# Attention pair schedule: order of the value products in the shared outer slots, and the vector engine's ordering when it refills the score tile

A Trainium2 kernel in raw Bass, reviewed for correctness before it was run.

## The reference

~~~python
import numpy as np
import jax
import jax.numpy as jnp
def _softmax(x, axis=-1):
    return jax.nn.softmax(x, axis=axis)
def _gelu(x):
    return jax.nn.gelu(x, approximate=True)
def _silu(x):
    return jax.nn.silu(x)
def _sigmoid(x):
    return jax.nn.sigmoid(x)
def _layernorm(x, axis=-1, eps=1e-05):
    m = jnp.mean(x, axis=axis, keepdims=True)
    v = jnp.var(x, axis=axis, keepdims=True)
    return (x - m) / jnp.sqrt(v + eps)
def _scatter_add(tgt, idx, src, axis=0):
    return tgt.at[idx].add(src)
def _segment_sum(src, seg, n):
    return jax.ops.segment_sum(src, seg, n)
kernel_name = 'mk_prb_d2_jaxref_r8_a6a3e3'
def setup_inputs(seed: int=0):
    np.random.seed(seed)
    _w = jnp.asarray
    def _L0_attn_setup():
        import jax, jax.numpy as jnp
        import numpy as np
        N_STATE = 64
        SEQ_L = 512
        BATCH, HCH = (16, 64)
        DT_MIN, DT_MAX = (0.001, 0.1)
        def _make_DPLR_HiPPO(N):
            P = np.sqrt(1 + 2 * np.arange(N))
            A = P[:, None] * P[None, :]
            A = np.tril(A) - np.diag(np.arange(N))
            nhippo = -A
            p = 0.5 * np.sqrt(2 * np.arange(1, N + 1) + 1.0)
            q = 2 * p
            S = nhippo + p[:, None] * q[None, :]
            Lambda, V = np.linalg.eig(S)
            Vc = V.conj().T
            p_t = Vc @ p
            q_t = Vc @ q.conj()
            return (Lambda, p_t, q_t, Vc)
        def _ri(z):
            return np.stack([z.real, z.imag], axis=-1).astype(np.float32)
        def _cplx(x_ri):
            return x_ri[..., 0] + 1j * x_ri[..., 1]
        def _s4_kernel(Lambda, p, q, B, Ct, step, L):
            Omega = jnp.exp(-2j * jnp.pi * (jnp.arange(L) / L))
            g = 2.0 / step * ((1.0 - Omega) / (1.0 + Omega))
            c = 2.0 / (1.0 + Omega)
            denom = g[:, None] - Lambda[None, :]
            cauchy = lambda v: (v[None, :] / denom).sum(-1)
            k00 = cauchy(Ct.conj() * B)
            k01 = cauchy(Ct.conj() * p)
            k10 = cauchy(q.conj() * B)
            k11 = cauchy(q.conj() * p)
            at_roots = c * (k00 - k01 * (1.0 / (1.0 + k11)) * k10)
            return jnp.fft.ifft(at_roots, L).real
        key = jax.random.key(seed)
        k_u, k_ct, k_b, k_d, k_ls = jax.random.split(key, 5)
        Lambda, p, q, Vc = _make_DPLR_HiPPO(N_STATE)
        u = jax.random.normal(k_u, (BATCH, HCH, SEQ_L), dtype=jnp.float32)
        Ct_ri = jax.random.normal(k_ct, (1, N_STATE, 2), dtype=jnp.float32) / np.sqrt(N_STATE)
        Bp = jax.random.normal(k_b, (N_STATE, 1), dtype=jnp.float32) / np.sqrt(N_STATE)
        D = jax.random.uniform(k_d, (1,), dtype=jnp.float32)
        log_step = jax.random.uniform(k_ls, (1,), dtype=jnp.float32, minval=np.log(DT_MIN), maxval=np.log(DT_MAX))
        return {'u': u, 'Lambda_ri': jnp.asarray(_ri(Lambda)), 'p_ri': jnp.asarray(_ri(p)), 'q_ri': jnp.asarray(_ri(q)), 'Vc_ri': jnp.asarray(_ri(Vc)), 'Ct_ri': Ct_ri, 'Bp': Bp, 'D': D, 'log_step': log_step}
    _L0_attn_in = _L0_attn_setup()
    def _L0_ffn_setup():
        import jax, jax.numpy as jnp
        import numpy as np
        D_MODEL = 512
        D_FF = 1376
        key = jax.random.key(seed)
        k1, k2, k3, k4 = jax.random.split(key, 4)
        x = jax.random.normal(k1, (2, 256, D_MODEL), dtype=jnp.float32)
        W_gate = jax.random.normal(k2, (D_FF, D_MODEL), dtype=jnp.float32) * D_MODEL ** (-0.5)
        W_up = jax.random.normal(k3, (D_FF, D_MODEL), dtype=jnp.float32) * D_MODEL ** (-0.5)
        W_down = jax.random.normal(k4, (D_MODEL, D_FF), dtype=jnp.float32) * D_FF ** (-0.5)
        return {'x': x, 'W_gate': W_gate, 'W_up': W_up, 'W_down': W_down}
    _L0_ffn_in = _L0_ffn_setup()
    def _L1_attn_setup():
        import jax, jax.numpy as jnp
        import numpy as np
        H = 32
        DN = 128
        DR = 64
        DV = 128
        DQ = DN + DR
        HID = 512
        NEG_INF = -1e+30
        key = jax.random.key(seed)
        k0, k1, k2, k3 = jax.random.split(key, 4)
        B, S = (4, 128)
        hidden_states = jax.random.normal(k0, (B, S, HID), dtype=jnp.float32)
        wq = jax.random.normal(k1, (HID, H * DQ), dtype=jnp.float32) * 0.02
        wkv = jax.random.normal(k2, (HID, H * (DN + DV) + DR), dtype=jnp.float32) * 0.02
        wo = jax.random.normal(k3, (H * DV, HID), dtype=jnp.float32) * 0.02
        return {'hidden_states': hidden_states, 'wq': wq, 'wkv': wkv, 'wo': wo}
    _L1_attn_in = _L1_attn_setup()
    def _L1_ffn_setup():
        import jax, jax.numpy as jnp
        import numpy as np
        B, S, D, O, E, R = (4, 256, 512, 512, 8, 16)
        SCALING = 32.0 / 16.0
        MAX_THRESHOLD = 0.125
        key = jax.random.key(seed)
        ks = jax.random.split(key, 8)
        return {'x': jax.random.normal(ks[0], (B, S, D), jnp.float32), 'W_base': jax.random.normal(ks[1], (O, D), jnp.float32) * (1.0 / np.sqrt(D)), 'b_base': jax.random.normal(ks[2], (O,), jnp.float32) * 0.02, 'W_gate': jax.random.normal(ks[3], (E, D), jnp.float32) * (1.0 / np.sqrt(D)), 'W_thr': jax.random.normal(ks[4], (D,), jnp.float32) * (1.0 / np.sqrt(D)), 'b_thr': jax.random.normal(ks[5], (1,), jnp.float32) * 0.02, 'A_w': jax.random.normal(ks[6], (E, R, D), jnp.float32) * (1.0 / np.sqrt(D)), 'B_w': jax.random.normal(ks[7], (E, O, R), jnp.float32) * (1.0 / np.sqrt(R))}
    _L1_ffn_in = _L1_ffn_setup()
    _d = {'L0_attn_u': _L0_attn_in['u'], 'L0_attn_Lambda_ri': _L0_attn_in['Lambda_ri'], 'L0_attn_p_ri': _L0_attn_in['p_ri'], 'L0_attn_q_ri': _L0_attn_in['q_ri'], 'L0_attn_Vc_ri': _L0_attn_in['Vc_ri'], 'L0_attn_Ct_ri': _L0_attn_in['Ct_ri'], 'L0_attn_Bp': _L0_attn_in['Bp'], 'L0_attn_D': _L0_attn_in['D'], 'L0_attn_log_step': _L0_attn_in['log_step'], 'L0_ffn_W_gate': _L0_ffn_in['W_gate'], 'L0_ffn_W_up': _L0_ffn_in['W_up'], 'L0_ffn_W_down': _L0_ffn_in['W_down'], 'L1_attn_wq': _L1_attn_in['wq'], 'L1_attn_wkv': _L1_attn_in['wkv'], 'L1_attn_wo': _L1_attn_in['wo'], 'L1_ffn_W_base': _L1_ffn_in['W_base'], 'L1_ffn_b_base': _L1_ffn_in['b_base'], 'L1_ffn_W_gate': _L1_ffn_in['W_gate'], 'L1_ffn_W_thr': _L1_ffn_in['W_thr'], 'L1_ffn_b_thr': _L1_ffn_in['b_thr'], 'L1_ffn_A_w': _L1_ffn_in['A_w'], 'L1_ffn_B_w': _L1_ffn_in['B_w']}
    _x0 = _d['L0_attn_u']
    _d['L0_attn_u'] = jax.random.normal(jax.random.fold_in(jax.random.key(seed), 1), (4, 256, 512), dtype=_x0.dtype)
    del _x0
    return _d
def reference(L0_attn_u, L0_attn_Lambda_ri, L0_attn_p_ri, L0_attn_q_ri, L0_attn_Vc_ri, L0_attn_Ct_ri, L0_attn_Bp, L0_attn_D, L0_attn_log_step, L0_ffn_W_gate, L0_ffn_W_up, L0_ffn_W_down, L1_attn_wq, L1_attn_wkv, L1_attn_wo, L1_ffn_W_base, L1_ffn_b_base, L1_ffn_W_gate, L1_ffn_W_thr, L1_ffn_b_thr, L1_ffn_A_w, L1_ffn_B_w):
    def _L0_attn_ref(u, Lambda_ri, p_ri, q_ri, Vc_ri, Ct_ri, Bp, D, log_step):
        import jax, jax.numpy as jnp
        import numpy as np
        N_STATE = 64
        SEQ_L = 512
        BATCH, HCH = (16, 64)
        DT_MIN, DT_MAX = (0.001, 0.1)
        def _make_DPLR_HiPPO(N):
            P = np.sqrt(1 + 2 * np.arange(N))
            A = P[:, None] * P[None, :]
            A = np.tril(A) - np.diag(np.arange(N))
            nhippo = -A
            p = 0.5 * np.sqrt(2 * np.arange(1, N + 1) + 1.0)
            q = 2 * p
            S = nhippo + p[:, None] * q[None, :]
            Lambda, V = np.linalg.eig(S)
            Vc = V.conj().T
            p_t = Vc @ p
            q_t = Vc @ q.conj()
            return (Lambda, p_t, q_t, Vc)
        def _ri(z):
            return np.stack([z.real, z.imag], axis=-1).astype(np.float32)
        def _cplx(x_ri):
            return x_ri[..., 0] + 1j * x_ri[..., 1]
        def _s4_kernel(Lambda, p, q, B, Ct, step, L):
            Omega = jnp.exp(-2j * jnp.pi * (jnp.arange(L) / L))
            g = 2.0 / step * ((1.0 - Omega) / (1.0 + Omega))
            c = 2.0 / (1.0 + Omega)
            denom = g[:, None] - Lambda[None, :]
            cauchy = lambda v: (v[None, :] / denom).sum(-1)
            k00 = cauchy(Ct.conj() * B)
            k01 = cauchy(Ct.conj() * p)
            k10 = cauchy(q.conj() * B)
            k11 = cauchy(q.conj() * p)
            at_roots = c * (k00 - k01 * (1.0 / (1.0 + k11)) * k10)
            return jnp.fft.ifft(at_roots, L).real
        L = u.shape[-1]
        Lambda = _cplx(Lambda_ri)
        p = _cplx(p_ri)
        q = _cplx(q_ri)
        Vc = _cplx(Vc_ri)
        Ct = _cplx(Ct_ri).reshape(-1)
        B = (Vc @ Bp.astype(Vc.dtype)).reshape(-1)
        step = jnp.exp(log_step)[0]
        K = _s4_kernel(Lambda, p, q, B, Ct, step, L).astype(u.dtype)
        n = 2 * L
        y = jnp.fft.irfft(jnp.fft.rfft(u, n=n) * jnp.fft.rfft(K, n=n), n=n)[..., :L]
        return y + D[0] * u
    def _L0_ffn_ref(x, W_gate, W_up, W_down):
        import jax, jax.numpy as jnp
        import numpy as np
        D_MODEL = 512
        D_FF = 1376
        out_shape = x.shape[:-1] + (W_down.shape[0],)
        xf = x.reshape(-1, x.shape[-1])
        up = jnp.einsum('td,fd->tf', xf, W_up)
        gate = jax.nn.silu(jnp.einsum('td,fd->tf', xf, W_gate))
        h = gate * up
        y = jnp.einsum('tf,df->td', h, W_down)
        return y.reshape(out_shape)
    def _L1_attn_ref(hidden_states, wq, wkv, wo):
        import jax, jax.numpy as jnp
        import numpy as np
        H = 32
        DN = 128
        DR = 64
        DV = 128
        DQ = DN + DR
        HID = 512
        NEG_INF = -1e+30
        B, S, D = hidden_states.shape
        q = jnp.einsum('bsd,de->bse', hidden_states, wq).reshape(B, S, H, DQ)
        kv = jnp.einsum('bsd,de->bse', hidden_states, wkv)
        k = kv[..., :H * DN].reshape(B, S, H, DN)
        v = kv[..., H * DN:H * (DN + DV)].reshape(B, S, H, DV)
        scale = DQ ** (-0.5)
        scores = jnp.einsum('bqhd,bkhd->bhqk', q[..., :DN], k) * scale
        causal = jnp.tril(jnp.ones((S, S), dtype=bool))
        scores = jnp.where(causal[None, None], scores, NEG_INF)
        probs = jax.nn.softmax(scores, axis=-1)
        attn = jnp.einsum('bhqk,bkhd->bqhd', probs, v).reshape(B, S, H * DV)
        return jnp.einsum('bse,ed->bsd', attn, wo)
    def _L1_ffn_ref(x, W_base, b_base, W_gate, W_thr, b_thr, A_w, B_w):
        import jax, jax.numpy as jnp
        import numpy as np
        B, S, D, O, E, R = (4, 256, 512, 512, 8, 16)
        SCALING = 32.0 / 16.0
        MAX_THRESHOLD = 0.125
        base = jnp.einsum('bsd,od->bso', x, W_base) + b_base
        xf = x.reshape(-1, D)
        gate = jax.nn.softmax(xf @ W_gate.T, axis=-1)
        thr = jax.nn.sigmoid(xf @ W_thr + b_thr[0]) * MAX_THRESHOLD
        adapted = gate - thr[:, None]
        selected = (adapted >= 0).astype(x.dtype)
        w = adapted * selected
        wsum = jnp.sum(w, axis=-1, keepdims=True)
        wsum = jnp.where(wsum == 0, jnp.ones_like(wsum), wsum)
        w = w / wsum
        h = jnp.einsum('nd,erd->ner', xf, A_w)
        moe = jnp.einsum('ner,ne,eor->no', h, w, B_w) * SCALING
        return base + moe.reshape(base.shape)
    x = L0_attn_u
    xn = _layernorm(x, axis=-1)
    x = x + _L0_attn_ref(xn, L0_attn_Lambda_ri, L0_attn_p_ri, L0_attn_q_ri, L0_attn_Vc_ri, L0_attn_Ct_ri, L0_attn_Bp, L0_attn_D, L0_attn_log_step) + _L0_ffn_ref(xn, L0_ffn_W_gate, L0_ffn_W_up, L0_ffn_W_down)
    xn = _layernorm(x, axis=-1)
    x = x + _L1_attn_ref(xn, L1_attn_wq, L1_attn_wkv, L1_attn_wo) + _L1_ffn_ref(xn, L1_ffn_W_base, L1_ffn_b_base, L1_ffn_W_gate, L1_ffn_W_thr, L1_ffn_b_thr, L1_ffn_A_w, L1_ffn_B_w)
    return x
_drawn_inputs = setup_inputs
def setup_inputs(seed=0):
    import zlib
    import numpy as np
    out = dict(_drawn_inputs(seed))
    spreads = {}
    factors = {'L0_attn_Lambda_ri': 8.0,
     'L0_attn_p_ri': 8.0,
     'L0_attn_q_ri': 8.0,
     'L0_attn_Vc_ri': 8.0,
     'L0_attn_Ct_ri': 8.0,
     'L0_attn_Bp': 8.0,
     'L1_attn_wq': 8.0,
     'L1_ffn_b_base': 6.463}
    for name, (base, spread) in spreads.items():
        noise = np.random.default_rng([zlib.crc32(name.encode()), seed]).standard_normal(out[name].shape)
        drawn = base * np.exp(spread * noise) if base else spread * noise
        out[name] = jnp.asarray(drawn.astype(out[name].dtype))
    for name, factor in factors.items():
        out[name] = (out[name] * factor).astype(out[name].dtype)
    return out
~~~

## The kernel before

This version failed with a data race:

~~~text
RaceCondition: Single-core race (core 0)
WRITE(prob) without proper synchronization with prior op READ(prob) which is DVE instruction #437, but this WRITE is only synchronized with DVE instructions through #436.
Prior Instruction I-4585 : DVE StreamTranspose wait:S[norm_done]>=7 out=[dt.float32@probT_set:[[384, 128], [1, 384]]] in=[dt.float32@prob_set:[[384, 128], [32, 4], [128, 3], [1, 32]]]  update:S[block_turned]++1
Current Instruction I-4592 : DVE TENSOR_TENSOR_REDUCE_ADD_MIN out=[dt.float32@prob_set:[[384, 128], [1, 128]], dt.float32@top_set+2:[[4, 128], [1, 1]]] in=[dt.float32@banks_set+2560:[[4096, 128], [1, 128]], dt.float32@mask_set+128:[[256, 128], [1, 128]], 300000000000000000000000000000000000000, -0.009021097956087902] isa_opcode=174 verify=True op_name=TENSOR_TENSOR_REDUCE_ADD_MIN rd1_en=True subdim=0 shape=CustomDveShape.TTSS imm2=0.0 row=1 perf_max=0 stateful=False 
~~~

Parts that the change does not touch are left out, as marked.

~~~python
from contextlib import ExitStack
import concourse.bass as bass
from concourse import mybir
P = 128
F32 = mybir.dt.float32
F32R = mybir.dt.float32r
ALU = mybir.AluOpType
ACT = mybir.ActivationFunctionType
AX_X = mybir.AxisListType.X
BATCH, SEQ, DM = 4, 256, 512
TOK = BATCH * SEQ
NT = TOK // P
KD = DM // P
HALF = TOK // 2
TH = NT // 2
FF = 1376
NF = (FF + P - 1) // P
NS = 64
ND = 3
PAIR_TILES = 2 * ND
FT = KD // 2
HEADS, DH = 32, 128
QK_SCALE = float(192) ** -0.5
GH = 4
NG = HEADS // GH
PAIRS = GH * BATCH
PAIRED = 2
K_UNIT = 8.0
NE, RANK = 8, 16
ER = NE * RANK
WC = DM + ER + NE + 2
CUT = 384
LINE = 512
EPS = 1e-5
NEG = -1e30
MAX_THRESHOLD, SCALING = 0.125, 2.0
P1, P6, P2, P7, P4, P5, P3 = range(7)
NP = 7
EVACUATED = P2, P4, P5, P3
U2, C11, C11_LO, U3, C21, C21_LO, U4, C22, C22_LO, C12, C12_LO = range(1, 12)
NM = 11
LAST_VALUES = P1, P6, P2, P3
LAST_MIXES = {U2: 1, C11: 2, C11_LO: 3, C12: 4, C12_LO: 5}
FIRST_BOUNCED, LAST_BOUNCED = 6, 10
def with_pairs(slots, by_pe):
    steps = []
    for p, fill in enumerate(slots):
        turned = [p - 1] if p - 1 in by_pe else []
        landed = [p - 2] if p - 2 not in by_pe else []
        steps += [("S", p)]
        if not landed and p % 2 and p > 1:
            steps += [("E", p - 2)]
        steps += [("T", n) for n in turned] + [("H", n) for n in landed]
        if not landed:
            steps += [("U", n) for n in turned]
        steps += [("X", p)]
        made = 0
        for at, step in enumerate(fill):
            steps.append(step)
            made += step[0] in "PQW"
            if at == 0:
                steps += [("R", p)]
            if at == 1 and p not in by_pe:
                steps += [("Z", p)]
            if step[0] in "PQW" and made == 2 and landed:
                steps += [("O", p - 2)]
            if step[0] in "PQW" and made == 3 and landed and p % 2:
                steps += [("E", p - 2)]
        if made < 3 and landed and p % 2:
            steps += [("E", p - 2)]
        if landed:
            steps += [("U", n) for n in turned]
        steps += [("O", n) for n in turned]
    return steps
AHEAD_V = range(BATCH)
HALF_D = DM // 2
MIDDLE_SLOTS = [
    [("L", 0, P5), ("P", 0, P3), ("P", 1, P1), ("L", 0, P3), ("W", 0, 0), ("W", 0, 1)],
    [("P", 1, P6), ("W", 0, 2), ("P", 1, P2), ("W", 0, 3)],
    [("L", 1, P2), ("P", 1, P7), ("W", 0, 4), ("P", 1, P4), ("W", 0, 5)],
    [("L", 1, P4), ("P", 1, P5), ("W", 0, 6), ("L", 1, P5), ("W", 0, 7), ("K", 3), ("D", 2), ("D", 3)],
    [("P", 1, P3), ("Q", 0, P1), ("L", 1, P3), ("Q", 0, P6)],
    [("Q", 0, P2), ("P", 2, P1), ("M", 0, P2), ("Q", 0, P7)]]
FIRST_SLOTS = [
    [("L", 0, P5), ("P", 0, P3), ("P", 1, P1), ("L", 0, P3)],
    [("P", 1, P6), ("P", 1, P2)],
    [("L", 1, P2), ("P", 1, P7), ("Q", 0, P1), ("P", 1, P4)],
    [("L", 1, P4), ("P", 1, P5), ("Q", 0, P6), ("L", 1, P5)],
    [("P", 1, P3), ("Q", 0, P2), ("L", 1, P3)],
    [("M", 0, P2), ("P", 2, P1), ("Q", 0, P7)]]
OUTER_SLOTS = [
    [("P", 2, P6), ("Q", 0, P4), ("P", 2, P2), ("M", 0, P4), ("D", 4), ("D", 5), ("K", 4)],
    [("L", 2, P2), ("P", 2, P7), ("P", 2, P4), ("L", 2, P4), ("P", 2, P5), ("W", 1, 0)],
    [("L", 2, P5), ("P", 2, P3), ("W", 1, 1), ("Q", 0, P5), ("L", 2, P3), ("Q", 0, P3)],
    [("M", 0, P5), ("Q", 1, P1), ("M", 0, P3), ("P", 3, P1), ("Q", 1, P6), ("W", 1, 2)],
    [("Q", 1, P2), ("P", 3, P6), ("M", 1, P2), ("Q", 1, P7), ("W", 1, 3), ("K", 5)],
    [("P", 3, P2), ("Q", 1, P4), ("L", 3, P2), ("P", 3, P7), ("M", 1, P4), ("P", 3, P4), ("W", 1, 4), ("L", 3, P4)],
    [("Q", 1, P5), ("W", 1, 5), ("P", 3, P5), ("M", 1, P5), ("Q", 1, P3), ("L", 3, P5)],
    [("M", 1, P3), ("P", 3, P3), ("W", 1, 6), ("L", 3, P3), ("W", 1, 7), ("D", 6), ("D", 7)],
    [("P", 4, P1), ("P", 4, P6), ("P", 4, P2)],
    [("L", 4, P2), ("P", 4, P7), ("P", 4, P4), ("L", 4, P4), ("P", 4, P5)]]
LAST_SLOTS = MIDDLE_SLOTS[0:5] + [
    [("Q", 0, P2), ("P", 2, P1), ("M", 0, P2), ("Q", 0, P3)],
    [("P", 2, P6), ("M", 0, P3), ("P", 2, P2), ("L", 2, P2), ("P", 2, P7), ("D", 4), ("D", 5)],
    [("P", 2, P4), ("Q", 1, P1), ("L", 2, P4), ("Q", 1, P6)],
    [("Q", 1, P2), ("P", 2, P5), ("M", 1, P2), ("Q", 1, P3), ("L", 2, P5)],
    [("M", 1, P3), ("P", 2, P3), ("P", 3, P1), ("L", 2, P3), ("P", 3, P6)],
    [("P", 3, P2), ("W", 1, 0), ("L", 3, P2), ("P", 3, P7), ("P", 3, P4)],
    [("L", 3, P4), ("P", 3, P5), ("W", 1, 1)],
    [("L", 3, P5), ("P", 3, P3), ("W", 1, 2)],
    [("L", 3, P3), ("W", 1, 3), ("W", 1, 4)],
    [("W", 1, 5), ("W", 1, 6)],
    [("W", 1, 7), ("W", 2, 0)]]
FIRST = [("D", 0), ("D", 1), ("K", 2), ("K", 3), ("D", 2), ("D", 3)] + with_pairs(
    FIRST_SLOTS + OUTER_SLOTS, range(-2, FIRST_BOUNCED))
FIRST = [step for step in FIRST if step[1] >= 0]
MIDDLE = [("D", 0), ("D", 1), ("K", 2)] + with_pairs(MIDDLE_SLOTS + OUTER_SLOTS, ())
LAST = [("D", 0), ("D", 1), ("K", 2)] + with_pairs(LAST_SLOTS, range(LAST_BOUNCED, PAIRS)) + [
    ("T", 15), ("U", 15), ("W", 2, 1), ("W", 2, 2), ("O", 15), ("E", 15)] + [
    ("W", 2, t) for t in range(TH - 1, NT - 1)] + [
    ("W", 2, NT - 1, slice(0, HALF_D)), ("W", 2, NT - 1, slice(HALF_D, DM))]
def by_tensor(steps, n):
    return steps is FIRST and n < FIRST_BOUNCED or steps is LAST and n >= LAST_BOUNCED
def adds(steps):
    return [s for s in steps if s[0] == "W"]
def is_long(step):
    return step[0] == "P" and step[2] in EVACUATED or step[0] == "Q" and step[2] in (P4, P5, P3)
def turns(steps, long):
    if long:
        before = [("P", 0, P2), ("P", 0, P4), ("P", 0, P5)] if steps is FIRST else [("P", 0, P4), ("P", 0, P5)]
    elif steps is FIRST:
        before = [("V", b) for b in AHEAD_V] + [("P", 0, i) for i in (P1, P6, P7)]
    else:
        before = [("P", 0, i) for i in (P1, P6, P7)]
    return len(before), before + [s for s in steps if s[0] in "PQW" and is_long(s) == long]
HEAD_BEGIN, HEAD_END = ["scale", "S1", P1, "S3", "S2", P6], [P2, "S4", P7, P4, P5, P3]
def forms(h, *parts):
    return [("form", h, part) for part in parts]
def value_forms(c, *parts):
    return [("wv", c, part) for part in parts]
WO = [("wo", r, h) for r in range(2) for h in range(PAIRED)]
NEXT_HEADS = forms(4, "scale", "S1", P1, "S3", "S2", P6)
SPLITS = (
    value_forms(1, "V1", "V24") + forms(1, P4, P5) + value_forms(1, "VS1", "VS3", "VS2", "V67") + forms(1, P3)
    + value_forms(1, "VS4", "V35") + forms(2, *HEAD_BEGIN) + forms(2, P2, "S4", P7, P4) + WO[0:2] + forms(2, P5, P3)
    + forms(3, *HEAD_BEGIN) + forms(3, P2) + value_forms(0, "V1") + forms(3, "S4", P7, P4, P5, P3)
    + value_forms(0, "V24", "VS1", "VS3", "VS2") + forms(4, *HEAD_BEGIN) + value_forms(0, "V67")
    + forms(4, P2, "S4", P7, P4) + value_forms(0, "VS4", "V35") + forms(4, P5, P3)
    + forms(5, *HEAD_BEGIN[:-1]) + WO[2:4] + forms(5, P6, P2, "S4", P7))
LAST_SPLITS = [task for task in SPLITS if task[0] == "form" and task[1] < GH or task[0] == "wv" and task[1] == 1
               or task[0] == "wo"]
AHEAD_SPLITS = (
    value_forms(0, "V1", "V24", "VS1", "VS3", "VS2") + [("v", 0, None), ("v", 1, None)] + forms(1, *HEAD_BEGIN)
    + [("v", 2, None), ("v", 3, None)] + value_forms(0, "V67", "VS4", "V35") + forms(1, P2, "S4", P7))
PIECES = [("wv", 1, 0), ("wv", 1, 1)] + WO[0:2] + [("wv", 0, 0), ("wv", 0, 1)] + WO[2:4]
LAST_PIECES = PIECES[0:2] + WO
AHEAD_PIECES = 4
RING = 2
WARM_UP = 24, 5
TOEP_AFTER = 6
BLOCKS = 4
def matmul3(nc, out, w_hi, w_lo, x_hi, x_lo, first, last):
    nc.tensor.matmul(out, w_hi, x_hi, start=first, stop=False)
    nc.tensor.matmul(out, w_hi, x_lo, start=False, stop=False)
    return nc.tensor.matmul(out, w_lo, x_hi, start=False, stop=last)
def as_f32(ap):
    return ap.bitcast(F32)
def layer0(nc, sem, shared, ins, ffn_sb, token_sb, expert_sb, small_sb, mix_sb):
    acc, xT_hi, xT_lo, ident, ident_dram, banks, y_done = shared
    (x, w_gu, w_down, lam, p_ri, q_ri, ct, vc, bp, d_skip, log_step, om_rows, om_cols, tables,
     w_comb, b_base, b_thr, w_expb) = ins
    G, D = 0, 4
    (hT_hi, hT_lo, hF, gu_stage, form_hi, form_lo, s1, work, sums, wd_hi, wd_lo, wd_stage, toep_hi, toep_lo, tab,
     gu_hi, gu_lo, mixed_f, silu_d) = ffn_sb
    tF_hi, tF_lo, xT_last = token_sb
    wc_hi, wc_lo, wb_hi, wb_lo, s4, *hwT = expert_sb
    vcs, bps, omc, cs, A, sm, ex, exi, bb, vv, dsk, st, mv, ln, gt = small_sb
    mixed, tT_hi, tT_lo, b1, mixed_ready = mix_sb
    xh = hF
    cos_t = tab[:, 0:FT * DM].rearrange("p (t l) -> p t l", t=FT)
    sin_t = tab[:, FT * DM:2 * FT * DM].rearrange("p (t l) -> p t l", t=FT)
    wc_stage = tab[:, 0:KD * WC].rearrange("p (k n) -> p k n", k=KD)
    wb_stage = tab[:, KD * WC:KD * WC + DM]
    bias = s4[:, 7, :]
    om = s4[0:NS, 2:5, :]
    xh_f = s4[:, 2:6, :]
    b1_f = s4[:, 6:8, :].rearrange("p a (t n) -> p (a t) n", n=2 * P)
    u2, u3 = sums[:, 0], sums[:, 1]
    silu_1, silu_2, p1 = (work[:, i] for i in range(3))
    uv = s4[:, 0, :].rearrange("p (a t j) -> p a t j", a=2, t=FT)
    hg = s4[:, 0:3, :].rearrange("p a b -> p (a b)")[:, 0:NT * (WC - DM)].rearrange("p (t n) -> p t n", t=NT)
    hw = s4[:, 3:5, :].rearrange("p a (t n) -> p (a t) n", n=ER)
    ge = s4[:, 5, 0:NT * NE].rearrange("p (t e) -> p t e", t=NT)
    gw = s4[:, 6, 0:NT * NE].rearrange("p (t e) -> p t e", t=NT)
    x_loaded = [sem(f"x_loaded{t}") for t in range(NT)]
    ident_loaded = sem("ident_loaded")
    gu_loaded = [sem(f"gu_loaded{i}") for i in range(2)]
    wd_loaded = [sem(f"wd_loaded{i}") for i in range(2)]
    s4_loaded = sem("s4_loaded")
    om_loaded = sem("om_loaded")
    tab_loaded = sem("tab_loaded")
    wc_loaded = sem("wc_loaded")
    bias_loaded = sem("bias_loaded")
    gu_hi_done = sem("gu_hi_done")
    gu_ready = sem("gu_ready")
    f_added = sem("f_added")
    f_hi_done = sem("f_hi_done")
    f_ready = sem("f_ready")
    f_prod = sem("f_prod")
    f_copied = sem("f_copied")
    f_mix = sem("f_mix")
    g_done = sem("g_done")
    x_copied = sem("x_copied")
    f_kept = sem("f_kept")
    b1_copied = sem("b1_copied")
    f_mixed = sem("f_mixed")
    f_mixed_hi = sem("f_mixed_hi")
    f_mixed_ready = sem("f_mixed_ready")
    gate_loaded = sem("gate_loaded")
    gate_hi_done = sem("gate_hi_done")
    gate_ready = sem("gate_ready")
    gu_used = sem("gu_used")
    wait_passed = sem("wait_passed")
    silu_done = sem("silu_done")
    h_done = sem("h_done")
    h_hi_done = sem("h_hi_done")
    h_lo_done = sem("h_lo_done")
    wd_hi_done = sem("wd_hi_done")
    wd_ready = sem("wd_ready")
    wd_used = sem("wd_used")
# ... lines 231 to 274 left out
    F_ORDER = P1, P2, P6, P7, P4, P5, P3
    F_SHORT = P1, P2, P6, P7
    F_PLACE = {P1: 0, P2: 1, P6: 2, P3: 3, P7: 4, P4: 5, P5: 6}
    BY_RAW, BY_S2, BY_S3, BY_S1, BY_S4 = 1, 2, 3, 4, 5
    F_C11, F_U2, F_U3, F_C21, F_U4, F_C22, F_C12 = range(1, 8)
    SHORT_BANKS = D, D + 1, D + 2
# ... lines 281 to 987 left out
    def tensor_program(pe, ahead):
# ... lines 989 to 994 left out
        def direct_tile(n):
# ... lines 996 to 1003 left out
            for m in range(2):
                if not half:
                    pe.wait_ge(gu_ready, 2 * f + m)
                for k in range(KD):
# ... lines 1008 to 1010 left out
        def f_wait(f, i):
            new = f == ND
            if i == P1:
# ... lines 1014 to 1016 left out
                else:
                    pe.wait_ge(silu_done, f_silu(f - 1, 0))
            elif i == P2 and not new:
                pe.wait_ge(f_mix, f_mixes(f - 1, F_U2))
            elif i == P6:
# ... lines 1022 to 1187 left out
def attention(nc, sem, shared, ins, late_sb, lasting_sb, pair_sb, mixed_ready, free):
# ... lines 1189 to 1194 left out
    HALF_G = GH * DH // 2
    h_lo_done, comb_ready, xT_done, moe_added = free
    LONG, SHORT, S, O = (0, 1), (3, 6, 2), 4, 7
    SHORT_FROM = 1
# ... lines 1199 to 1227 left out
    t_done = sem("t_done")
    block_turned = sem("block_turned")
    bounce_out = sem("bounce_out")
    bounce_in = [sem(f"bounce_in{i}") for i in range(2)]
# ... lines 1232 to 1305 left out
    def row_tiles(p):
        yield 0, prob[:, 0:P], banks[:, S + p % 2, 0:P], mask[:, P:2 * P]
        yield 1, prob[:, P:3 * P], banks[:, S + p % 2, 2 * P:4 * P], mask[:, :]
    def bounces(g, n):
        return g * PAIRS + n - FIRST_BOUNCED
    def landings(g, n):
# ... lines 1312 to 1320 left out
    def sync_program(sp):
# ... lines 1322 to 1325 left out
        def load_vo(g, i, src):
            if i is not None:
                sp.wait_ge(vo_ready, pieces(g, i) - RING)
            sp.dma_start(wvo_stage[:, (i or 0) % RING], src).then_inc(vo_loaded[(i or 0) % RING], 16)
        def source(g, i, task):
            kind, n, h = task
            return w_v[g + (i >= 4), 2 * n + h] if kind == "wv" else w_o[g * GH + n * PAIRED + h]
        def bounce_pair(g, steps, n):
            turn = bounces(g, n)
            sp.wait_ge(block_turned, turn + 1)
            if n >= FIRST_BOUNCED + 2 or steps is not FIRST:
                sp.sem_inc(wait_passed, 1)
                sp.wait_ge(bounce_in[n % 2], landings(g, n - 2))
# ... lines 1339 to 1348 left out
        def group(g, steps):
            order = LAST_PIECES if steps is LAST else PIECES
            for step in steps:
                kind, n = step[0], step[1]
                if kind == "D" and n < len(order):
                    load_vo(g, n, source(g, n if steps is not LAST else 0, order[n]))
                elif kind == "K":
                    load_qk(g, n)
# ... lines 1357 to 1414 left out
    def prepare_values(pool, turn, c, part, loaded, released, used):
# ... lines 1416 to 1436 left out
        else:
# ... lines 1438 to 1446 left out
            else:
                pool.wait_ge(vo_ready, released)
                cols = slice(HALF + c * HALF_G, HALF + (c + 1) * HALF_G)
                src, at, last = two(wvo_stage[:, 1]), (xT_hi[:, 0:2, cols], xT_lo[:, 0:2, cols]), P3
            if used is not None:
                pool.wait_ge(vprod_done, used + last)
            elif last in (P7, P3):
# ... lines 1454 to 1470 left out
    def gpsimd_program(pool):
# ... lines 1472 to 1480 left out
        def group(g, steps):
            order = LAST_PIECES if steps is LAST else PIECES
            loads = 16 * len(PIECES) // RING
            for kind, n, what in LAST_SPLITS if steps is LAST else SPLITS:
# ... lines 1485 to 1499 left out
                else:
                    if n or steps is not FIRST:
                        pool.wait_ge(w_done, w_count(g, steps, ("W", n, NT - 1)))
                    hi, lo = wo_hi[:, what], wo_lo[:, what]
# ... lines 1504 to 1510 left out
    def qk_evac_hi(act, g, steps, h, i):
        (src, hi, _), (src_full, full) = evacuated(steps, h, i)
        act.wait_ge(mix_done, mixes(g, h, {P2: C11, P4: C21, P5: C22, P3: C12}[i]))
        if h or steps is not FIRST:
            act.wait_ge(s_done, g * PAIRS + h * BATCH - (2 if i in (P2, P4) else 0))
        nc.scalar.activation(full, src_full, ACT.Copy)
# ... lines 1517 to 1597 left out
            first = half * HALF + (2 * j + r) * P
            cols = slice(first, first + P)
            for c in range(FT):
                ins = matmul3(nc, bank[:, r], left[0][:, k0 + c, cols], left[1][:, k0 + c, cols],
                              right[0][:, c], right[1][:, c], c == 0, c == FT - 1)
        ins.then_inc(vprod_done, 1)
    def value_evac_hi(act, g, steps, j, i):
        bank = two(turn_bank(steps, ("Q", j, i)))
        if i == P1:
            act.wait_ge(vprod_done, value_products(g, steps, j, P1))
            if j and steps is LAST:
                act.wait_ge(vmix_done, value_mixes(g, steps, 0, C11))
            elif j or steps is not FIRST:
                act.wait_ge(vmix_done, g * (2 * NM) + (j - 1) * NM + C22)
            nc.scalar.activation(two(u3v[:, :]), bank, ACT.Copy).then_inc(vp1_copied, 1)
        elif i in EVACUATED:
            b, cols = value_place(j, i)
            act.wait_ge(vmix_done, value_mixes(g, steps, j, {P2: C11, P4: C21, P5: C22, P3: C12}[i]))
            if i in (P4, P5):
                act.wait_ge(o_done, g * PAIRS + BATCH + b + 1)
            elif steps is not FIRST:
                act.wait_ge(o_done, g * PAIRS - BATCH + b + 1)
            nc.scalar.activation(v_full[:, b, cols], bank[:, 1], ACT.Copy)
            nc.scalar.activation(v_hi[:, b, cols], bank[:, 0], ACT.Copy).then_inc(vhi_done, 1)
    def value_evac_lo(dve, g, steps, j, i):
        b, cols = value_place(j, i)
        dve.wait_ge(vhi_done, value_evacs(g, steps, j, i))
        nc.vector.tensor_tensor(v_lo[:, b, cols], two(turn_bank(steps, ("Q", j, i)))[:, 0], as_f32(v_hi[:, b, cols]),
                                ALU.subtract).then_inc(vmix_done, 1)
    def combine_values(dve, g, steps, j, i):
        bank, p1, u2 = two(turn_bank(steps, ("Q", j, i))), two(u3v[:, :]), u2v(j)
        dve.wait_ge(vprod_done, value_products(g, steps, j, i))
        if i == P6:
            dve.wait_ge(vp1_copied, g * 2 + j + 1)
            if steps is not FIRST:
                dve.wait_ge(o_done, g * PAIRS - BATCH + j + 3)
            nc.vector.tensor_tensor(u2, p1, bank, ALU.add).then_inc(vmix_done, 1)
        elif i == P2:
            nc.vector.tensor_tensor(bank, p1, bank, ALU.add).then_inc(vmix_done, 1)
        elif i == P7:
            dve.wait_ge(vmix_done, value_mixes(g, steps, j, U2))
            nc.vector.tensor_tensor(p1, u2, bank, ALU.add).then_inc(vmix_done, 1)
        elif i == P4:
            dve.wait_ge(vmix_done, value_mixes(g, steps, j, U3))
            nc.vector.tensor_tensor(bank, p1, bank, ALU.subtract).then_inc(vmix_done, 1)
        elif i == P5:
            nc.vector.tensor_tensor(u2, u2, bank, ALU.add).then_inc(vmix_done, 1)
            nc.vector.tensor_tensor(bank, p1, bank, ALU.add).then_inc(vmix_done, 1)
        else:
            dve.wait_ge(vmix_done, value_mixes(g, steps, j, U2 if steps is LAST else U4))
            nc.vector.tensor_tensor(bank, u2, bank, ALU.add).then_inc(vmix_done, 1)
    def tensor_ahead(pe, part):
        if part == 0:
            pe.wait_ge(vo_ready, 2)
            for b in AHEAD_V[0:2]:
                first_values(pe, b)
            return
        if part == 1:
            for b in AHEAD_V[2:4]:
                first_values(pe, b)
            pe.wait_ge(mixed_ready, TH)
        for i in (None, (P1,), (P6, P2), (P7,), (P4,), (P5,))[part]:
            wait_turn(pe, 0, FIRST, ("P", 0, i))
            product(pe, 0, 0, i, turn_bank(FIRST, ("P", 0, i)))
    def scalar_ahead(act, part):
        if part == 0:
            for b in AHEAD_V:
                first_values_evac(act, b)
            copy_p1(act, 0, 0, turn_bank(FIRST, ("P", 0, P1)))
        elif part == 1:
            qk_evac_hi(act, 0, FIRST, 0, P2)
        else:
            qk_evac_hi(act, 0, FIRST, 0, P4)
            qk_evac_hi(act, 0, FIRST, 0, P5)
    def vector_ahead(dve, part):
        if part == 0:
            combine(dve, 0, FIRST, 0, P6)
            combine(dve, 0, FIRST, 0, P2)
        elif part == 1:
            qk_evac_lo(dve, 0, FIRST, 0, P2)
        elif part == 2:
            combine(dve, 0, FIRST, 0, P7)
        elif part == 3:
            combine(dve, 0, FIRST, 0, P4)
        else:
            qk_evac_lo(dve, 0, FIRST, 0, P4)
            combine(dve, 0, FIRST, 0, P5)
    def scalar_program(act):
        def group(g, steps):
            for step in steps:
                kind, n = step[0], step[1]
                if kind == "P" and step[2] == P1:
                    copy_p1(act, g, n, turn_bank(steps, step))
                elif kind == "P" and step[2] in EVACUATED:
                    qk_evac_hi(act, g, steps, n, step[2])
                elif kind == "Q":
                    value_evac_hi(act, g, steps, n, step[2])
                elif kind == "U":
                    act.wait_ge(t_done, turned(steps, n))
                    act.wait_ge(o_done, g * PAIRS + n)
                    nc.scalar.activation(second_keys(n), by_block(banks[:, S + n % 2, 0:3 * P])[:, 2], ACT.Copy)
                    nc.scalar.activation(pT_hi[:, :], banks[:, S + n % 2, 0:2 * P], ACT.Copy).then_inc(pT_hi_done, 1)
                elif kind == "H":
                    act.wait_ge(bounce_in[n % 2], landings(g, n))
                    act.wait_ge(o_done, g * PAIRS + n)
                    nc.scalar.activation(by_block(pT_hi[:, :]), landed(n)[:, 0:2], ACT.Copy).then_inc(pT_hi_done, 1)
                elif kind == "X":
                    act.wait_ge(s_top, g * PAIRS + n + 1)
                    for r, pr, _, _ in row_tiles(n):
                        ins = nc.scalar.activation(pr, pr, ACT.Exp, bias=top[:, n % 2, r:r + 1], scale=-1.0,
                                                   accum_out=total[:, n % 2, r:r + 1])
                    ins.then_inc(exp_done, 1)
                elif kind == "R":
                    act.wait_ge(inv_done, g * PAIRS + n + 1)
                    for r, pr, _, _ in row_tiles(n):
                        ins = nc.scalar.activation(pr, pr, ACT.Copy, scale=inv[:, n % 2, r:r + 1])
                    ins.then_inc(norm_done, 1)
                elif kind == "E":
                    act.wait_ge(o_done, g * PAIRS + n + 1)
                    if n in (1, 3) and steps is not FIRST:
                        act.wait_ge(w_done, w_count(g, steps, ("W", 0, 3 if n == 1 else 7)))
                    if n in (9, 11) and steps is LAST:
                        act.wait_ge(vprod_done, value_products(g, steps, 1, P3))
                    elif n in (9, 11):
                        act.wait_ge(w_done, w_count(g, steps, ("W", 1, 3 if n == 9 else 7)))
                    nc.scalar.activation(o_part(steps, n)[0], banks[:, O], ACT.Copy).then_inc(oT_hi_done, 1)
        groups(act, group)
    def vector_program(dve):
        def group(g, steps):
            for step in steps:
                kind, n = step[0], step[1]
                if kind == "S":
                    dve.wait_ge(s_done, g * PAIRS + n + 1)
                    if n and by_tensor(steps, n - 1):
                        dve.wait_ge(t_done, turned(steps, n - 1))
                    dve.sem_inc(wait_passed, 1)
                    for r, pr, sc, ma in row_tiles(n):
                        ins = nc.vector.tensor_tensor_reduce(out=pr, in0=sc, in1=ma, scale=-QK_SCALE / K_UNIT,
                                                             scalar=3e38, op0=ALU.add, op1=ALU.min,
                                                             accum_out=top[:, n % 2, r:r + 1])
                    ins.then_inc(s_top, 1)
                elif kind == "R":
                    dve.wait_ge(exp_done, g * PAIRS + n + 1)
                    nc.vector.reciprocal(inv[:, n % 2, :], total[:, n % 2, :]).then_inc(inv_done, 1)
                elif kind == "P" and step[2] != P1:
                    combine(dve, g, steps, n, step[2])
                elif kind == "L":
                    qk_evac_lo(dve, g, steps, n, step[2])
                elif kind == "Q" and step[2] != P1:
                    combine_values(dve, g, steps, n, step[2])
                elif kind == "M":
                    value_evac_lo(dve, g, steps, n, step[2])
                elif kind == "W":
                    t, part = step[2], w_cols(step)
                    dve.wait_ge(w_done, w_count(g, steps, step))
                    nc.vector.tensor_tensor(acc[:, t, part], acc[:, t, part], turn_bank(steps, step)[:, part],
                                            ALU.add).then_inc(w_added, 1)
                elif kind == "Z":
                    dve.wait_ge(norm_done, g * PAIRS + n + 1)
                    if n > FIRST_BOUNCED or steps is not FIRST:
                        dve.wait_ge(bounce_out, 16 * bounces(g, n))
                    nc.vector.transpose(probT[:, :], prob[:, :].rearrange("p (b c n) -> p c b n", b=3,
                                                                          c=BLOCKS)).then_inc(block_turned, 1)
                elif kind == "U":
                    dve.wait_ge(pT_hi_done, g * PAIRS + n + 1)
                    nc.vector.tensor_tensor(pT_lo[:, :], banks[:, S + n % 2, 0:2 * P],
                                            as_f32(pT_hi[:, :]), ALU.subtract).then_inc(pT_ready, 1)
                elif kind == "H":
                    dve.wait_ge(pT_hi_done, g * PAIRS + n + 1)
                    nc.vector.tensor_tensor(by_block(pT_lo[:, :]), landed(n)[:, 0:2], by_block(as_f32(pT_hi[:, :])),
                                            ALU.subtract).then_inc(pT_ready, 1)
                elif kind == "E":
                    hi, lo = o_part(steps, n)
                    dve.wait_ge(oT_hi_done, g * (PAIRS // 2) + n // 2 + 1)
                    nc.vector.tensor_tensor(lo, banks[:, O], as_f32(hi), ALU.subtract).then_inc(oT_ready, 1)
        dve.wait_ge(mask_loaded, 16)
        groups(dve, group)
    def tensor_program(pe):
        def group(g, steps):
            order = LAST_PIECES if steps is LAST else PIECES
            for step in steps:
                kind, n = step[0], step[1]
                if kind == "P":
                    wait_turn(pe, g, steps, step)
                    product(pe, g, n, step[2], turn_bank(steps, step))
                elif kind == "Q":
                    value_product(pe, g, steps, n, step[2])
                elif kind == "W":
                    t = step[2]
                    wait_turn(pe, g, steps, step)
                    pe.wait_ge(vo_ready, pieces(g, order.index(("wo", n - 1, PAIRED - 1)) if n else -1))
                    pe.wait_ge(oT_ready, g * (PAIRS // 2) + BATCH * n - 1 + (t >= TH) + OT0)
                    late = n == 2 and steps is LAST
                    left, right = (late_oT, late_wo) if late else ((oT_hi, oT_lo), (wo_hi, wo_lo))
                    cols = slice(t * P, (t + 1) * P)
                    for k in range(PAIRED):
                        part = w_cols(step)
                        ins = matmul3(nc, turn_bank(steps, step)[:, part], left[0][:, k, cols], left[1][:, k, cols],
                                      right[0][:, k, part], right[1][:, k, part], k == 0, k == PAIRED - 1)
                    ins.then_inc(w_done, 1)
                elif kind == "S":
                    h, b = n // BATCH, n % BATCH
                    if b % 2 == 0:
                        pe.wait_ge(mix_done, mixes(g, h, C12_LO if b else C21_LO))
                    if n == 1 and steps is FIRST:
                        pe.wait_ge(moe_added, NT)
                    if n >= 2 or steps is not FIRST:
                        pe.wait_ge(s_top, g * PAIRS + n - 1)
                    keys = slice(b * SEQ, (b + 1) * SEQ)
                    nc.tensor.matmul(banks[:, S + n % 2, 0:P], q_full[:, b], k_full[:, b], start=True, stop=True)
                    ins = matmul3(nc, banks[:, S + n % 2, 2 * P:4 * P], qT_hi[:, b], qT_lo[:, b],
                                  kT_hi[:, keys], kT_lo[:, keys], True, True)
                    ins.then_inc(s_done, 1)
                elif kind == "T":
                    pe.wait_ge(norm_done, g * PAIRS + n + 1)
                    for block in range(3):
                        part = slice(block * P, (block + 1) * P)
                        ins = nc.tensor.transpose(banks[:, S + n % 2, part], prob[:, part], ident[:, :])
                    ins.then_inc(t_done, 1)
                elif kind == "O":
                    h, b = n // BATCH % GH, n % BATCH
                    pe.wait_ge(pT_ready, g * PAIRS + n + 1)
                    lo_done = C11_LO if b < 2 else C12_LO
                    if h == 0 and steps is FIRST:
                        pe.wait_ge(v_split, b + 1)
                    elif h == 0:
                        pe.wait_ge(vmix_done, (g - 1) * (2 * NM) + b % 2 * NM + (C21_LO if b < 2 else C22_LO))
                    elif h == PAIRED:
                        pe.wait_ge(vmix_done, value_mixes(g, steps, b % 2, lo_done))
                    if n % 2 == 0:
                        pe.wait_ge(oT_ready, g * (PAIRS // 2) + n // 2 + OT0)
                    cols = slice(b % 2 * SEQ, (b % 2 + 1) * SEQ)
                    d = slice(h * DH, (h + 1) * DH)
                    matmul3(nc, banks[:, O, cols], v_hi[:, b, d], v_lo[:, b, d], pT_hi[:, :], pT_lo[:, :],
                            True, False)
                    ins = nc.tensor.matmul(banks[:, O, cols.start + P:cols.stop], v_full[:, b, d], second_keys(n),
                                           start=False, stop=True)
                    ins.then_inc(o_done, 1)
        groups(pe, group)
    def credits(dve):
        dve.sem_inc(prod_done, PROD0)
        dve.sem_inc(mix_done, MIX0)
        dve.sem_inc(oT_ready, OT0)
        dve.sem_inc(credit_given, 1)
    return (sync_program, gpsimd_program, scalar_program, vector_program, tensor_program,
            gpsimd_ahead, scalar_ahead, vector_ahead, tensor_ahead, credits)
def build(nc, x, w_gu, w_down, lam, p_ri, q_ri, ct, vc, bp, d_skip, log_step, om_rows, om_cols, tables,
          w_comb, b_base, b_thr, w_expb, w_qk, w_v, w_o, identity, mask, out):
    bounce = nc.dram_tensor("bounce", (2, P, 3 * P), F32, kind="Internal").ap()
    with ExitStack() as ctx:
        def place(stack, *tensors):
            return [stack.enter_context(nc.sbuf_tensor(name, shape, dt)) for name, shape, dt in tensors]
        def split(name, shape):
            return (f"{name}_hi", shape, F32R), (f"{name}_lo", shape, F32R)
        def sem(name):
            return ctx.enter_context(nc.semaphore(name))
        def line_up(name):
            start = -(-nc.sbuf_base // 32) * 32
            place(ctx, (name, [P, -start % LINE // 4], F32))
        (ident,) = place(ctx, ("ident", [P, P], F32))
        small_sb = place(ctx, ("sm", [NS, 12], F32),
                         ("ex", [NS, 4], F32), ("exi", [NS, 1], mybir.dt.int32), ("bb", [NS, 8], F32),
                         ("vv", [NS, 16], F32), ("dsk", [P, 2], F32), ("st", [P, TH, 6], F32),
                         ("mv", [P, TH, 2], F32), ("ln", [P, 4, TH], F32), ("gt", [P, 10, NT], F32))
        line_up("before_acc")
        acc, xT_hi, xT_lo = place(ctx, ("acc", [P, NT, DM], F32), *split("xT", [P, KD, TOK]))
        with ExitStack() as late:
            late_sb = place(late, *split("v", [P, BATCH, GH * DH]), ("v_full", [P, BATCH, GH * DH], F32),
                            *split("oT", [P, PAIRED, TOK]), *split("wo", [P, PAIRED, DM]))
        with ExitStack() as late:
            _, v_rest = place(late, ("v_skip", [P, BATCH, GH * DH], F32), ("v_rest", [P, 2, BATCH, GH * DH], F32))
# ... lines 1869 to 1888 left out
        CHUNK, STAGE = HALF, 2 * KD * P
# ... lines 1890 to 1911 left out
        banks = ctx.enter_context(nc.psum_tensor("banks", [P, 8, DM], F32))
# ... lines 1913 to 1995 left out
ORDER = ["x", "w_gu", "w_down", "lam", "p_ri", "q_ri", "ct", "vc", "bp", "d_skip", "log_step", "om_rows", "om_cols",
         "tables", "w_comb", "b_base", "b_thr", "w_expb", "w_qk", "w_v", "w_o", "identity", "mask"]
def kernel(**inputs):
# ... lines 1999 to 2004 left out
    for name in ORDER:
        arrays[f"in_{name}"] = np.ascontiguousarray(data[name])
        args.append(nc.dram_tensor(f"in_{name}", arrays[f"in_{name}"].shape, F32, kind="ExternalInput").ap())
    out = nc.dram_tensor("out", (TOK, DM), F32, kind="ExternalOutput").ap()
# ... lines 2009 to 2012 left out
~~~

## The change

The outer slots, shared by the first and middle head groups, issue the second value block's P1 product ahead of the first block's P3. P3 moves into the next slot. The score step on the vector engine also waits on `block_turned` when the previous pair was turned by the vector transpose. This orders the refill of `prob` after that transpose has read it, as `t_done` already does for pairs turned on the tensor engine.

~~~diff
--- before.py
+++ after.py
@@ -90,10 +90,10 @@
     [("M", 0, P2), ("P", 2, P1), ("Q", 0, P7)]]
 OUTER_SLOTS = [
     [("P", 2, P6), ("Q", 0, P4), ("P", 2, P2), ("M", 0, P4), ("D", 4), ("D", 5), ("K", 4)],
     [("L", 2, P2), ("P", 2, P7), ("P", 2, P4), ("L", 2, P4), ("P", 2, P5), ("W", 1, 0)],
-    [("L", 2, P5), ("P", 2, P3), ("W", 1, 1), ("Q", 0, P5), ("L", 2, P3), ("Q", 0, P3)],
-    [("M", 0, P5), ("Q", 1, P1), ("M", 0, P3), ("P", 3, P1), ("Q", 1, P6), ("W", 1, 2)],
+    [("L", 2, P5), ("P", 2, P3), ("W", 1, 1), ("Q", 0, P5), ("L", 2, P3), ("Q", 1, P1)],
+    [("M", 0, P5), ("Q", 0, P3), ("P", 3, P1), ("M", 0, P3), ("Q", 1, P6), ("W", 1, 2)],
     [("Q", 1, P2), ("P", 3, P6), ("M", 1, P2), ("Q", 1, P7), ("W", 1, 3), ("K", 5)],
     [("P", 3, P2), ("Q", 1, P4), ("L", 3, P2), ("P", 3, P7), ("M", 1, P4), ("P", 3, P4), ("W", 1, 4), ("L", 3, P4)],
     [("Q", 1, P5), ("W", 1, 5), ("P", 3, P5), ("M", 1, P5), ("Q", 1, P3), ("L", 3, P5)],
     [("M", 1, P3), ("P", 3, P3), ("W", 1, 6), ("L", 3, P3), ("W", 1, 7), ("D", 6), ("D", 7)],
@@ -1729,8 +1729,10 @@
                 if kind == "S":
                     dve.wait_ge(s_done, g * PAIRS + n + 1)
                     if n and by_tensor(steps, n - 1):
                         dve.wait_ge(t_done, turned(steps, n - 1))
+                    elif n or steps is not FIRST:
+                        dve.wait_ge(block_turned, bounces(g, n - 1) + 1)
                     dve.sem_inc(wait_passed, 1)
                     for r, pr, sc, ma in row_tiles(n):
                         ins = nc.vector.tensor_tensor_reduce(out=pr, in0=sc, in1=ma, scale=-QK_SCALE / K_UNIT,
                                                              scalar=3e38, op0=ALU.add, op1=ALU.min,
~~~

## The check

The check is the build for the chip, then a run in the instruction-level simulator with its race detector on. The run must end, and the outputs must be finite and agree with the reference within bounds. The ways it can end:

A. it passes
B. a data race: two accesses to the same memory (SBUF, PSUM or DRAM) that nothing orders, a PSUM bank conflict among them
C. a semaphore race: a wait that different increments can meet, or an increment or clear that is not ordered with a wait and can change what the wait sees
D. deadlock or hang: instructions wait on each other for ever, whether the build finds the cycle, the simulator stops, or the run times out
E. NaN or inf turns up in an output or on the way
F. wrong values: finite, but they differ from the reference by more than the check allows
G. a read of memory that was never written or still holds another tile's data, or an access out of bounds
H. the build refuses the kernel: no space, an operand or instruction that the hardware rules do not allow, or a check of the builder such as low-precision accumulation
I. the chip stops the program with an error

## The review, before the run

**`prob`, the reported race.** Z(n-1) reads all of `prob`, and S(n) overwrites it on the same engine. The new `dve.wait_ge(block_turned, bounces(g, n - 1) + 1)` waits on the increment carried by that transpose.
- FIRST: pairs 0–5 take the `t_done` branch for n = 1..6. At n = 7 the target is 0+6-6+1 = 1, which is Z(6). At n = 0 there is no wait and nothing to protect.
- Group 1, n = 0: the target is 16-1-6+1 = 10. FIRST turns pairs 6..15, which is ten.
- Group 7, n = 0: the target is 106 = 10 + 6·16. At n = 10 it names Z(9). From n = 11 `by_tensor` selects `t_done`.

Z is emitted at fill index 1. Every slot has at least two entries, so each target belongs to an earlier DVE instruction and cannot deadlock.

**Other pair buffers.** `probT` is guarded by `bounce_out`. `top`, `total` and `inv` alternate by parity and are chained through `s_top`, `exp_done`, `inv_done` and `norm_done`. `pT_hi` and `pT_lo` wait on `o_done` and `pT_hi_done`.

**Banks.** The short sequence stays W(1,1), Q(1,P1), P(3,P1), Q(1,P6), W(1,2). The long sequence stays P(2,P3), Q(0,P5), Q(0,P3), P(3,P2). The rotation gives the same banks as before. Q(0,P3) reuses P(2,P3)'s long bank, which L(2,P3) frees in slot 8. In `with_pairs`, R, Z, O(7) and E(7) still follow the same fill indices or product counts.

**`u3v`.** Q(1,P1) overwrites it through the scalar engine after `(j - 1) * NM + C22`. The last reader for block 0 is the second operation of P5, which is C22. P3 reads only `u2v(0)`. Safe.

**`vmix_done`, `vhi_done`, `vp1_copied`.** P1 increments neither of the first two. DVE still produces U4, C22, C22_LO, C12, C12_LO and then block 1's U2. The scalar evacuations remain P5 then P3. Safe.

**`vprod_done`, the place that deserves least trust.** `value_products` is not shown. `used + last` and `LAST_VALUES` suggest a fixed formula rather than one that follows the step list. A formula would give Q(0,P3) number 7 and Q(1,P1) number 8, while the tensor engine now increments in the opposite order.
- The scalar copy of P1 would then wait for 8, which is late but safe. The tensor engine reaches Q(0,P3) after S(9) without needing that copy, so there is no cycle.
- DVE's wait for 7 before combining P3 would be met by P1. DVE has by then passed H(7), which waits on `pT_hi_done` from the scalar H(7). That follows the scalar wait for 8 in program order, so the read is ordered after the P3 product. This holds in FIRST and MIDDLE, since pair 7 is bounced in both.
- GpSimd's next V35 form for `c` = 0 also waits on `vprod_done`. It comes after `forms(4, P2, "S4", P7, P4)`. The schedule suggests one buffer per form, so form (4,P4) should wait for P(3,P4) in slot 11, after Q(0,P3) in slot 9. That wait is in omitted code.

If the count follows the step list, all three waits are direct.

**Consumers of the later P3.** O(10) needs C12_LO of block 0 in slot 12, and M(0,P3) runs in slot 9. Q(1,P6) still follows it. `u2v(j)` is separate for each j.

**Deadlock.** In slot 9 DVE runs S, H(7), M(0,P5), R, Q(0,P3), Z. The scalar engine runs H(7), X, R, then the P3 evacuation. The cross waits between these steps point backwards.

**Numerics, shapes, space.** Operands and arithmetic are unchanged.

**What remains.** The earlier run stopped at S(7), so that version never exercised the later bounce traffic, and much of its sync code is not shown. A further unordered access there is the main risk.

A 0.68, B 0.21, C 0.02, D 0.04, E 0.01, F 0.02, G 0.01, H 0.01, I 0.00

Forecast: A

## The result

The version passed the check. It also gave the right result on a Trainium2 chip.

## Why

**The reported race.** The failing write read `banks_set+2560`, which is bank 5 with 512 floats per bank. That is `S + 1`, so the pair is odd. The transpose it raced had waited for `norm_done` >= 7, which is n = 6 in the first group. The write is therefore the first row tile of S(7), and the read is Z(6). Both are on the vector engine, and the old `"S"` branch had no wait that reached Z(6).

The new line `dve.wait_ge(block_turned, bounces(g, n - 1) + 1)` waits on the increment that Z(n-1) itself carries.
- At S(7) the target is 0 + 6 - 6 + 1 = 1.
- At pair 0 of group 1 it is 16 - 1 - 6 + 1 = 10, and FIRST turned pairs 6 to 15, which is ten.
- At pair 0 of group 7 it is 106 = 10 + 6·16.

Z(n-1) stands earlier than S(n) in the vector engine's own code, so the wait cannot block itself.

Two small slips would have broken this, and a third would have weakened it (not run):
- Without `+ 1`, the wait would pass one transpose early and leave the same race.
- With `bounces(g, n) + 1`, S(n) would wait for Z(n), which stands after it on the same engine, and the engine would stop.
- With `elif n:` alone, pair 0 of each later group would lose its wait on Z(15). It would then lean on a longer path: the tensor engine's S(0) waits on `mix_done` for C21_LO, which by the step list the vector engine makes at L(4,P4), after Z(15). `mixes` is left out, so that path is not settled here.

**The order of the value products.** The constants number a block's `vmix_done` increments as U4 = 7, C22 = 8, C22_LO = 9, C12 = 10, C12_LO = 11. After the change the vector engine issues Q(0,P5), M(0,P5), Q(0,P3), M(0,P3), which gives exactly 7 to 11. The old outer slots had Q(0,P3) before M(0,P5), so C12 was the ninth increment and C22_LO the tenth.

If `value_mixes` is the fixed formula that the explicit `(g - 1) * (2 * NM) + b % 2 * NM` suggests, the old order holds a cycle in FIRST:
- On the scalar engine, the evacuation of Q(0,P3) in slot 8 stands before H(7) in slot 9. It would wait for 10, which was M(0,P5).
- On the vector engine, H(7) stands before M(0,P5), and H(7) waits for `pT_hi_done` from the scalar engine's H(7).

The scalar engine would wait for the vector engine's M(0,P5), while the vector engine waited at its H(7) for the scalar engine's H(7). The old run stopped earlier, at S(7), so this was not run. The new order removes it under either reading of `value_mixes`.

**`u3v`.** The scalar copy of Q(1,P1) waits for `g * (2 * NM) + (j - 1) * NM + C22`. That increment belongs to the second operation of Q(0,P5), the last reader of block 0's `p1`. Q(0,P3) reads `u2` and its bank only, so issuing Q(1,P1) before it does `u3v` no harm.

**Banks.** Q(1,P1) is short and Q(0,P3) is long, so swapping them leaves each bank sequence as it was.

**Not settled.** `value_products` is left out. If it is a fixed formula, P1's copy waits one product late. P3's combine is then ordered by that late wait followed by H(7). The GpSimd wait `used + last` also depends on omitted code. The passing run shows that these places hold but does not say by which route. No run shown has one hunk without the other.

## On a chip

The simulator pass alone leaves open whether the real timing of the engines meets an ordering that its model does not cover; here the version also gave the right result on a Trainium2 chip. The Trainium skill's "VectorE: DVE Perf Modes" page says the per-instruction drain does not make a same-engine read after a write safe; nothing shown measures the overwrite after a read that the new wait guards.

## The review in hindsight

The forecast was right. The deciding step was the count of `bounces(g, n - 1) + 1` at the first bounced pair, at a group boundary and in the last group, together with the remark that each target belongs to an earlier instruction of the same engine.

There is one real flaw. The line "DVE still produces U4, C22, C22_LO, C12, C12_LO" is true of the new order, but "still" is wrong. The old slots ended one fill with `("Q", 0, P3)` and began the next with `("M", 0, P5)`, so C12 came before C22_LO. Comparing both lists with `C22, C22_LO, C12, C12_LO` would have shown that the first hunk brings the increments into line with their numbers, and probably removes a cycle. The review treated that hunk only as a risk to be cleared. Its handling of `vprod_done` for the scalar and vector engines, working out both possible formulas, was sound.

## What to carry to other kernels

When a tile is refilled by the engine that last read it, look for a wait or an explicit drain that reaches that read, directly or through another engine, and count the wait's target at the first use, at each group boundary and where another path takes over. When steps are reordered under one counting semaphore, list the increments in the new order beside the constants the waits use, and do the same for the old order. A run that stops at a race says nothing about later code, so trace that part for cycles as if it were new.
